# A change to a kernel

A Trainium2 kernel in Tile for eight cores. Each change is traced through the code before it is run; then its result is given, and at the end why.

## The inputs

From the reference program:

~~~python
kernel_name = 'mk_adaln_d1_jaxref_r8_b2aa2c'
~~~

The reference program's inputs, by name, type and shape, before any split over the cores:

~~~text
L0_attn_x: bfloat16 [32, 256, 128]
L0_attn_W_qkv: bfloat16 [3072, 128]
L0_attn_b_qkv: bfloat16 [3072]
L0_attn_W_o: bfloat16 [128, 1024]
L0_attn_b_o: bfloat16 [128]
L0_ffn_gate_weight: bfloat16 [32, 128]
L0_ffn_gate_bias: bfloat16 [32]
L0_ffn_w_gate: bfloat16 [32, 128, 64]
L0_ffn_w_up: bfloat16 [32, 128, 64]
L0_ffn_w_down: bfloat16 [32, 64, 128]
L0_ffn_shared_w_gate: bfloat16 [128, 64]
L0_ffn_shared_w_up: bfloat16 [128, 64]
L0_ffn_shared_w_down: bfloat16 [64, 128]
L0_ffn_anchor_w_gate: bfloat16 [16, 128, 32]
L0_ffn_anchor_w_up: bfloat16 [16, 128, 32]
L0_ffn_anchor_w_down: bfloat16 [16, 32, 128]
L0_c: bfloat16 [32, 128]
L0_wmod: bfloat16 [128, 768]
~~~

## The kernel

This version passes the check below.

~~~python
from contextlib import ExitStack
from concourse import mybir
from concourse.kernels.custom_comms.mesh import tile_mesh_allgather_device
F32 = mybir.dt.float32
BF16 = mybir.dt.bfloat16
ACT = mybir.ActivationFunctionType
ALU = mybir.AluOpType
AX = mybir.AxisListType
NEG = -1.0e30
def input_shard_spec():
    ax = ("core_a", "core_b", "hbm")
    return {"L0_attn_x": (ax, None, None), "L0_c": (ax, None)}
def kernel(tc, ins, outs):
    nc = tc.nc
    x, out = ins["L0_attn_x"], outs[0]
    rg = [list(range(8))]
    V, A, G = nc.vector, nc.scalar, nc.gpsimd
    def mm(o, lhsT, rhs, start, stop):
        nc.tensor.matmul(o, lhsT=lhsT, rhs=rhs, start=start, stop=stop, skip_group_check=True)
    es = ExitStack()
    with es:
        cp = es.enter_context(tc.sbuf_pool(name="const", bufs=1))
        wk = es.enter_context(tc.sbuf_pool(name="work", bufs=2))
        pt = es.enter_context(tc.sbuf_pool(name="pt", bufs=4))
        def ct(shape, dt, name):
            return cp.tile(shape, dt, name=name)
        X = ct([128, 8, 128], BF16, "X")
        xv = x.rearrange("b (p k) d -> p b (k d)", k=2)
        Xv = X[:].rearrange("p (b k) d -> p b (k d)", k=2)
        c4 = ct([4, 128], BF16, "c4")
        nc.scalar.dma_start(out=c4[:], in_=ins["L0_c"][:, :])
        A.preload_act_table_set("natural_log_exp_and_others")
        nc.sync.dma_start(out=Xv[:, 0], in_=xv[:, 0])
        wmod = ct([128, 768], BF16, "wmod")
        nc.sync.dma_start(out=wmod[:], in_=ins["L0_wmod"][:, :])
        Wn = ct([128, 8, 384], BF16, "Wn")
        wsrc = ins["L0_attn_W_qkv"].rearrange("(j p c) D -> p j (c D)", p=128, c=3)
        nc.scalar.dma_start(out=Wn[:, 0:4], in_=wsrc[:, 0:4])
        nc.sync.dma_start(out=Xv[:, 1], in_=xv[:, 1])
        b8 = ct([8, 384], BF16, "b8")
        nc.sync.dma_start(out=b8[:], in_=ins["L0_attn_b_qkv"].rearrange("(j e) -> j e", j=8))
        nc.sync.dma_start(out=Wn[:, 4:8], in_=wsrc[:, 4:8])
        cwB = ct([128, 20, 1024], BF16, "cwB")
        brow = cwB[0:1, 0:3].rearrange("o a b -> o (a b)")
        nc.sync.dma_start(out=brow, in_=ins["L0_attn_b_qkv"].rearrange("(o e) -> o e", o=1))
        nc.sync.dma_start(out=Xv[:, 2:4], in_=xv[:, 2:4])
        Won = ct([128, 1024], BF16, "Won")
        nc.sync.dma_start(out=Won[:], in_=ins["L0_attn_W_o"][:, :])
        borow = ct([1, 128], BF16, "borow")
        nc.sync.dma_start(out=borow[:], in_=ins["L0_attn_b_o"].rearrange("(o e) -> o e", o=1))
        gwn = ct([32, 128], BF16, "gwn")
        nc.sync.dma_start(out=gwn[:], in_=ins["L0_ffn_gate_weight"][:, :])
        gb16 = ct([128, 32], BF16, "gb16")
        nc.sync.dma_start(
            out=gb16[:],
            in_=ins["L0_ffn_gate_bias"].rearrange("(o e) -> o e", o=1).to_broadcast([128, 32]),
        )
        ones = ct([128, 128], BF16, "ones")
        V.memset(ones[:], 1.0)
        ident = ct([128, 128], BF16, "ident")
        G.memset(ident[:], 1.0)
        G.affine_select(
            out=ident[:], in_=ident[:], pattern=[[1, 128]], compare_op=ALU.is_equal,
            fill=0.0, base=0, channel_multiplier=-1,
        )
        eps1 = ct([128, 1], F32, "eps1")
        V.memset(eps1[:], 1e-5)
        eps2 = ct([128, 1], F32, "eps2")
        V.memset(eps2[:], 1.1920929e-07)
        mhalf = ct([128, 4], F32, "mhalf")
        V.memset(mhalf[:], -0.5)
        maskM = ct([128, 4, 128], BF16, "maskM")
        G.memset(maskM[:], 0.0)
        G.affine_select(
            out=maskM[:], in_=maskM[:], pattern=[[0, 4], [1, 128]], compare_op=ALU.is_ge,
            fill=NEG, base=0, channel_multiplier=-1,
        )
        WqT = ct([128, 8, 128], BF16, "WqT")
        WkT = ct([128, 8, 128], BF16, "WkT")
        WvT = ct([128, 8, 128], BF16, "WvT")
        wvf = WvT[:].rearrange("p a b -> p (a b)")
        WoTb = ct([128, 4, 8, 128], BF16, "WoTb")
        bcol = ct([128, 8], BF16, "bcol")
        bv = ct([128, 1024], BF16, "bv")
        G.memset(bv[:], 0.0)
        sel = ct([128, 128], BF16, "sel")
        V.memset(sel[:], 0.0)
        V.memset(sel[0:1, :], 1.0)
        mod = ct([128, 6, 4], F32, "mod")
        gaB = ct([128, 4, 128], BF16, "gaB")
        bob = ct([1, 4, 128], BF16, "bob")
        dgb = ct([128, 4, 128], BF16, "dgb")
        gwT = ct([128, 32], BF16, "gwT")
        nT = ct([128, 1024], BF16, "nT")
        qes = ExitStack()
        qkp = qes.enter_context(tc.sbuf_pool(name="qkp", bufs=1))
        qT = qkp.tile([128, 8, 1024], BF16, name="qT")
        kT = qkp.tile([128, 8, 1024], BF16, name="kT")
        X1 = ct([128, 8, 128], F32, "X1")
        h2T = ct([128, 1024], BF16, "h2T")
        cwT = ct([48, 1024], BF16, "cwT")
        outS = ct([128, 8, 128], BF16, "outS")
        cwd = nc.dram_tensor("cwd", [48, 1024], BF16)
        wg = ct([128, 42 * 64], BF16, "wg")
        wu = ct([128, 42 * 64], BF16, "wu")
        wd = ct([128, 21, 128], BF16, "wd")
        mps = es.enter_context(tc.psum_pool(name="mps", bufs=2))
        mcur = [mps]
        es2 = ExitStack()
        vps = es2.enter_context(tc.psum_pool(name="vps", bufs=1))
        def mtile(shape, dt, name="m"):
            return mcur[0].tile(shape, dt, name=name, tag="m")
        def rsqrt_act(o, i, scale, eps):
            A.activation(o, i, ACT.Ln, bias=eps, scale=scale)
            A.activation(o, o, ACT.Exp, scale=-0.5)
        scT = ct([128, 2, 4], BF16, "scT")
        def warm(n):
            ps = vps.tile([128, 4, 128], F32, name="vp")
            for _ in range(n):
                mm(ps[:], ones[:], ones[:].unsqueeze(1).to_broadcast([128, 4, 128]), True, True)
        def mod_a():
            cps = mtile([128, 4], BF16)
            nc.tensor.transpose(cps[:], c4[:], ident[0:4, 0:4])
            sg = wk.tile([128, 4], F32, name="sg")
            A.activation(sg[:], cps[:], ACT.Exp, scale=-1.0)
            V.tensor_scalar(sg[:], sg[:], 1.0, None, ALU.add)
            V.reciprocal(sg[:], sg[:])
            scf = wk.tile([128, 4], F32, name="scf")
            V.tensor_tensor(scf[:], sg[:], cps[:], ALU.mult)
            V.tensor_copy(scT[:, 0], scf[:])
            V.tensor_tensor(scT[:, 1], scf[:], scT[:, 0], ALU.subtract)
        def mod_b():
            mp = mtile([128, 6, 4], F32)
            for j in range(6):
                for v in range(2):
                    mm(mp[:, j], wmod[:, j * 128:(j + 1) * 128], scT[:, v], j == 0 and v == 0, v == 1)
            V.tensor_copy(mod[:], mp[:])
            cv = mod[:].rearrange("p (a c) b -> p a c b", a=2)[:, :, 1]
            V.tensor_scalar(cv, cv, 1.0, None, ALU.add)
        def gates():
            gv = mod[:].rearrange("p (a c) b -> p a c b", a=2)[:, :, 2]
            gc = ct([128, 2, 4], F32, "gc")
            sgn = ct([128, 2, 4], F32, "sgn")
            V.tensor_scalar(sgn[:], gv, 0.0, 2.0, ALU.is_ge, ALU.mult)
            V.tensor_scalar(sgn[:], sgn[:], -1.0, None, ALU.add)
            V.tensor_tensor(gc[:], gv, sgn[:], ALU.mult)
            V.scalar_tensor_tensor(gc[:], gc[:], 0.25, sgn[:], ALU.max, ALU.mult)
            dga = ct([128, 4, 128], BF16, "dga")
            for b in range(4):
                G.tensor_scalar(dga[:, b], ident[:], gc[:, 0, b:b + 1], 1.0, ALU.mult, ALU.mult)
            yield
            yield
            yield
            gp = mtile([128, 4, 128], F32)
            mm(gp[:], ones[:], dga[:], True, True)
            yield
            A.copy(gaB[:], gp[:])
            for b in range(4):
                G.tensor_scalar(dgb[:, b], ident[:], gc[:, 1, b:b + 1], 1.0, ALU.mult, ALU.mult)
            tp = mtile([128, 8, 128], BF16)
            for j in range(8):
                nc.tensor.transpose(tp[:, j], Won[:, j * 128:(j + 1) * 128], ident[:])
            woT = ct([128, 8, 128], BF16, "woT")
            yield
            A.copy(woT[:], tp[:])
            yield
            for b in range(4):
                G.tensor_tensor(WoTb[:, b], woT[:],
                                gaB[:, b].unsqueeze(1).to_broadcast([128, 8, 128]), ALU.mult)
                G.tensor_tensor(bob[:, b], borow[:], gaB[0:1, b], ALU.mult)
            tp = mtile([128, 32], BF16)
            nc.tensor.transpose(tp[:], gwn[:], ident[0:32, 0:32])
            V.tensor_copy(gwT[:], tp[:])
        def ln1(b):
            late = b >= 2
            st = wk.tile([128, 2, 6], F32, name="st")
            mv = wk.tile([128, 2, 2], F32, name="mv")
            for k in range(2):
                V.bn_stats(st[:, k], X[:, 2 * b + k])
            for k in range(2):
                V.bn_aggr(mv[:, k], st[:, k])
            rs = wk.tile([128, 2], F32, name="rs")
            if late:
                yield
                G.tensor_scalar(rs[:], mv[:, :, 1], 1e-5, 1.0, ALU.add, ALU.mult)
                G.tensor_tensor(rs[:], rs[:], mhalf[:, 0:2], ALU.pow)
            else:
                rsqrt_act(rs[:], mv[:, :, 1], 1.0, eps1[:])
            yield
            xh = wk.tile([128, 2, 128], BF16, name="xh")
            for k in range(2):
                (G if late else V).tensor_scalar(xh[:, k], X[:, 2 * b + k], mv[:, k, 0:1], rs[:, k:k + 1],
                                                 ALU.subtract, ALU.mult)
            yield
            if late:
                yield
            tp = mtile([128, 2, 128], BF16)
            for k in range(2):
                nc.tensor.transpose(tp[:, k], xh[:, k], ident[:])
            hT = wk.tile([128, 256], BF16, name="hT")
            hq = wk.tile([128, 256], BF16, name="hq")
            V.tensor_scalar(hT[:], tp[:].rearrange("p k t -> p (k t)"), mod[:, 1, b:b + 1], mod[:, 0, b:b + 1],
                            ALU.mult, ALU.add)
            (G if late else V).tensor_tensor(hq[:], hT[:], hT[:], ALU.mult)
            yield
            sq = mtile([128, 256], F32)
            mm(sq[:], ones[:], hq[:], True, True)
            rr = wk.tile([128, 256], F32, name="rr")
            rsqrt_act(rr[:], sq[:], 1.0 / 128, eps2[:])
            (G if late else V).tensor_tensor(
                nT[:, b * 256:b * 256 + 256].rearrange("f (p k) -> f k p", k=2),
                hT[:].rearrange("f (k p) -> f k p", k=2), rr[:].rearrange("f (k p) -> f k p", k=2), ALU.mult)
        def w_prep(c, W, g, eng):
            tp = mtile([128, 4, 128], BF16)
            for j in range(4):
                nc.tensor.transpose(tp[:, j], Wn[:, 4 * g + j, c * 128:(c + 1) * 128], ident[:])
            dst = W[:, 4 * g:4 * g + 4]
            if eng is A:
                A.copy(dst, tp[:])
            else:
                eng.tensor_copy(dst, tp[:])
        def bias_prep():
            tp = mtile([128, 8], BF16)
            nc.tensor.transpose(tp[:], b8[:].rearrange("j (p c) -> j c p", c=3)[:, 1], ident[0:8, 0:8])
            V.tensor_copy(bcol[:], tp[:])
        def wv_prep(g):
            tp = mtile([128, 4, 128], BF16)
            for j in range(4):
                nc.tensor.transpose(tp[:, j], Wn[:, 4 * g + j, 256:384], ident[:])
            wv = wvf.rearrange("p (g par j d) -> p g par j d", g=2, par=2, j=4)
            tv = tp[:].rearrange("p j (par d) -> p par j d", par=2)
            V.tensor_copy(wv[:, g], tv)
            bsrc = brow.rearrange("o (g j par d c) -> o g c par j d", g=2, j=4, par=2, c=3)
            bdst = bv[0:1, :].rearrange("o (g par j d) -> o g par j d", g=2, par=2, j=4)
            G.tensor_copy(bdst[:, g], bsrc[:, g, 2])
        def qk(b, jj, c):
            tsl = slice(b * 256, b * 256 + 256)
            W, dst = ((WqT, qT), (WkT, kT))[c]
            ps = mtile([128, 2, 256], F32)
            for i in range(2):
                mm(ps[:, i], W[:, 2 * jj + i], nT[:, tsl], True, True)
            d = dst[:, 2 * jj:2 * jj + 2, tsl]
            if c == 0:
                A.copy(d, ps[:])
            else:
                V.tensor_tensor(d, ps[:], bcol[:, 2 * jj:2 * jj + 2].unsqueeze(2).to_broadcast([128, 2, 256]),
                                ALU.add)
        units = [(b, g, par) for b in range(4) for g in range(2) for par in range(2)]
        st_ = {}
        def scores(u, half):
            b, g, par = units[u]
            P = slice(par * 64, par * 64 + 64)
            t0 = b * 256
            d = st_.setdefault(u, {})
            if half == 0:
                sp = d["sA"] = spA.tile([128, 2, 4, 128], F32, name="sA")
                nm = d["nA"] = pt.tile([128, 4], F32, name="nA")
                mm(sp[:, 0], ident[:], maskM[:], True, False)
                for i in range(4):
                    k0 = kT[P, 4 * g + i, t0:t0 + 128]
                    mm(sp[:, 0, i], k0, qT[P, 4 * g + i, t0:t0 + 128], False, True)
                    mm(sp[:, 1, i], k0, qT[P, 4 * g + i, t0 + 128:t0 + 256], i == 0, True)
                V.tensor_reduce(nm[:], sp[:].rearrange("p a i q -> p i a q"), AX.XY, ALU.max, negate=True)
            else:
                sp = d["sB"] = spB.tile([128, 4, 128], F32, name="sB")
                nm = d["nB"] = pt.tile([128, 4], F32, name="nB")
                mm(sp[:], ident[:], maskM[:], True, False)
                for i in range(4):
                    mm(sp[:, i], kT[P, 4 * g + i, t0 + 128:t0 + 256], qT[P, 4 * g + i, t0 + 128:t0 + 256],
                       False, True)
                V.tensor_reduce(nm[:], sp[:], AX.X, ALU.max, negate=True)
        def exps(u, half):
            d = st_[u]
            if half == 0:
                sm = d["sm"] = pt.tile([128, 8], F32, name="sm")
                P0 = d["P0"] = pt.tile([128, 4, 256], BF16, name="P0")
                for i in range(4):
                    A.activation(P0[:, i].rearrange("p (a q) -> p a q", a=2), d["sA"][:, 0:2, i], ACT.Exp,
                                 bias=d["nA"][:, i:i + 1], accum_out=sm[:, i:i + 1])
            else:
                sm = d["sm"]
                P1 = d["P1"] = pt.tile([128, 4, 128], BF16, name="P1")
                for i in range(4):
                    A.activation(P1[:, i], d["sB"][:, i], ACT.Exp, bias=d["nB"][:, i:i + 1],
                                 accum_out=sm[:, 4 + i:5 + i])
        def values(u):
            b, g, par = units[u]
            vp = vps.tile([128, 2, 256], F32, name="vp")
            vc = (2 * g + par) * 256
            t0 = b * 256
            mm(vp[:], sel[:], bv[:, vc:vc + 256].unsqueeze(1).to_broadcast([128, 2, 256]), True, False)
            for k in range(2):
                mm(vp[:, k], nT[:, t0 + k * 128:t0 + k * 128 + 128], wvf[:, vc:vc + 256], False, True)
            st_[u]["vp"] = vp
        def vscale(u):
            d = st_[u]
            r = pt.tile([128, 8], F32, name="r")
            V.reciprocal(r[:], d["sm"][:])
            Vs = pt.tile([128, 8, 64], BF16, name="Vs")
            V.tensor_tensor(Vs[:], d["vp"][:].rearrange("p k (i d) -> p (k i) d", d=64),
                            r[:].unsqueeze(2).to_broadcast([128, 8, 64]), ALU.mult)
            d["Vs"] = Vs
        zts = {}
        def zstep(u, ih, eng):
            b, g, _ = units[u]
            if b not in zts:
                zts[b] = wk.tile([128, 8, 256], BF16, name="zT")
            zp = mtile([128, 2, 256], F32)
            for par, uu in ((0, u - 1), (1, u)):
                P = slice(par * 64, par * 64 + 64)
                d = st_[uu]
                for j in range(2):
                    i = 2 * ih + j
                    mm(zp[P, j], d["Vs"][:, i], d["P0"][:, i], j == 0, False)
                    mm(zp[P, j, 128:256], d["Vs"][:, 4 + i], d["P1"][:, i], False, True)
            j0 = 4 * g + 2 * ih
            if eng is A:
                A.copy(zts[b][:, j0:j0 + 2], zp[:])
            else:
                V.tensor_copy(zts[b][:, j0:j0 + 2], zp[:])
        def outproj(b):
            zT = zts[b]
            yp = mtile([128, 2, 128], F32)
            for k in range(2):
                mm(yp[:, k], ident[:], X[:, 2 * b + k], k == 0, False)
                mm(yp[:, k], ones[0:1, :], bob[:, b], False, False)
                for j in range(8):
                    mm(yp[:, k], zT[:, j].rearrange("f (p k) -> f k p", k=2)[:, k], WoTb[:, b, j], False, j == 7)
            yield
            A.copy(X1[:, 2 * b:2 * b + 2], yp[:])
            yield
            src = X1[:, 2 * b:2 * b + 2]
            st = wk.tile([128, 2, 6], F32, name="st2")
            mv = wk.tile([128, 2, 2], F32, name="mv2")
            for k in range(2):
                V.bn_stats(st[:, k], src[:, k])
                V.bn_aggr(mv[:, k], st[:, k])
            rs = wk.tile([128, 2], F32, name="rs2")
            G.tensor_scalar(rs[:], mv[:, :, 1], 1e-5, 1.0, ALU.add, ALU.mult)
            G.tensor_tensor(rs[:], rs[:], mhalf[:, 0:2], ALU.pow)
            xh = wk.tile([128, 2, 128], BF16, name="xh2")
            for k in range(2):
                G.tensor_scalar(xh[:, k], src[:, k], mv[:, k, 0:1], rs[:, k:k + 1],
                                ALU.subtract, ALU.mult)
            yield
            yield
            tp = mtile([128, 2, 128], BF16)
            for k in range(2):
                nc.tensor.transpose(tp[:, k], xh[:, k], ident[:])
            V.tensor_scalar(h2T[:, b * 256:b * 256 + 256].rearrange("f (p k) -> f k p", k=2), tp[:],
                            mod[:, 4, b:b + 1], mod[:, 3, b:b + 1], ALU.mult, ALU.add)
            if b % 2:
                yield
                yield from router(b // 2)
        def router(hb):
            t0 = hb * 512
            lp = mtile([128, 4, 32], F32)
            for k in range(4):
                mm(lp[:, k], h2T[:, t0 + k * 128:t0 + (k + 1) * 128], gwT[:], k == 0, True)
            s = wk.tile([128, 4, 32], F32, name="s")
            yield
            if hb == 0:
                A.activation(s[:], lp[:], ACT.Exp, scale=-1.0)
                yield
                V.tensor_scalar(s[:], s[:], 1.0, None, ALU.add)
                V.reciprocal(s[:], s[:])
            else:
                A.activation(s[:], lp[:], ACT.Tanh, scale=0.5)
                yield
                V.tensor_scalar(s[:], s[:], 0.5, 0.5, ALU.mult, ALU.add)
            scb = wk.tile([128, 4, 4, 8], F32, name="scb")
            scf = scb[:].rearrange("p k a b -> p k (a b)")
            V.tensor_tensor(scf, s[:], gb16[:].unsqueeze(1).to_broadcast([128, 4, 32]), ALU.add)
            m8 = wk.tile([128, 4, 4, 8], F32, name="m8")
            for k in range(4):
                for a in range(4):
                    V.max(m8[:, k, a], scb[:, k, a])
                if k == 1:
                    yield
            gs = wk.tile([128, 4, 8], F32, name="gs")
            G.memset(gs[:], NEG)
            V.tensor_tensor(gs[:, :, 0:4], m8[:, :, :, 0], m8[:, :, :, 1], ALU.add)
            gm = wk.tile([128, 4, 8], F32, name="gm")
            for k in range(4):
                V.max(gm[:, k], gs[:, k])
            yield
            pen = wk.tile([128, 4, 4], F32, name="pen")
            V.tensor_tensor(pen[:], gs[:, :, 0:4], gm[:, :, 1:2].to_broadcast([128, 4, 4]), ALU.is_ge)
            V.tensor_scalar(pen[:], pen[:], -1.0, 1.0e30, ALU.add, ALU.mult)
            msk = wk.tile([128, 4, 4, 8], F32, name="msk")
            mskf = msk[:].rearrange("p k a b -> p k (a b)")
            V.tensor_tensor(
                msk[:].rearrange("p k a b -> p (k a) b"), scb[:].rearrange("p k a b -> p (k a) b"),
                pen[:].rearrange("p k a -> p (k a)").unsqueeze(2).to_broadcast([128, 16, 8]), ALU.add)
            t8 = wk.tile([128, 4, 8], F32, name="t8")
            for k in range(4):
                V.max(t8[:, k], mskf[:, k])
            w = wk.tile([128, 4, 32], F32, name="w")
            V.tensor_tensor(w[:], mskf, t8[:, :, 5:6].to_broadcast([128, 4, 32]), ALU.is_ge)
            V.tensor_tensor(w[:], w[:], s[:], ALU.mult)
            ws = wk.tile([128, 4], F32, name="ws")
            V.tensor_reduce(ws[:], w[:], AX.X, ALU.add)
            yield
            V.tensor_scalar(ws[:], ws[:], 1e-20, 5.0, ALU.add, ALU.mult)
            V.reciprocal(ws[:], ws[:])
            cw = wk.tile([128, 4, 48], BF16, name="cw")
            V.tensor_tensor(cw[:, :, 0:32], w[:], ws[:].unsqueeze(2).to_broadcast([128, 4, 32]), ALU.mult)
            oh = wk.tile([128, 4, 16, 2], F32, name="oh")
            V.tensor_tensor(oh[:].rearrange("p k a b -> p k (a b)"), mskf,
                            t8[:, :, 0:1].to_broadcast([128, 4, 32]), ALU.is_ge)
            oh2 = wk.tile([128, 4, 16], F32, name="oh2")
            V.tensor_tensor(oh2[:], oh[:, :, :, 0], oh[:, :, :, 1], ALU.max)
            V.tensor_scalar(cw[:, :, 32:48], oh2[:], 0.1, None, ALU.mult)
            yield
            tp = mtile([48, 4, 128], BF16)
            for k in range(4):
                nc.tensor.transpose(tp[:, k], cw[:, k], ident[:])
            hs = slice(t0, t0 + 512)
            V.tensor_copy(cwT[:, hs], tp[:].rearrange("p k t -> p (k t)"))
            nc.sync.dma_start(out=cwd[:, hs], in_=cwT[:, hs])
            ev = cwd[0:32, hs].rearrange("(m e) t -> e m t", e=2)
            for m0 in range(0, 16, 4):
                for e in range(2):
                    nc.sync.dma_start(out=cwB[e * 64:(e + 1) * 64, m0:m0 + 4, hs],
                                      in_=ev[e, m0:m0 + 4].unsqueeze(0).to_broadcast([64, 4, 512]))
            av = cwd[32:48, hs].rearrange("(m e) t -> e m t", e=4)
            for e in range(4):
                nc.sync.dma_start(out=cwB[e * 32:(e + 1) * 32, 16:20, hs],
                                  in_=av[e].unsqueeze(0).to_broadcast([32, 4, 512]))
        def moe_weights():
            V.tensor_copy(wg[0:1, 0:1], nT[0:1, 0:1])
            V.tensor_copy(wu[0:1, 0:1], nT[0:1, 0:1])
            V.tensor_copy(wd[0:1, 0:16, 0:1], nT[0:1, 0:16].unsqueeze(2))
            for t, n in ((wg, "gate"), (wu, "up")):
                nc.sync.dma_start(out=t[:, 0:2048].rearrange("h (e i) -> h e i", i=64),
                                  in_=ins["L0_ffn_w_" + n].rearrange("e h i -> h e i"))
                nc.sync.dma_start(out=t[:, 2048:2560].rearrange("h (e i) -> h e i", i=32),
                                  in_=ins["L0_ffn_anchor_w_" + n].rearrange("e h i -> h e i"))
                nc.sync.dma_start(out=t[:, 2560:2624], in_=ins["L0_ffn_shared_w_" + n][:, :])
            nc.sync.dma_start(out=wd[:, 0:16],
                              in_=ins["L0_ffn_w_down"].rearrange("(m e) i h -> (e i) m h", e=2))
            nc.sync.dma_start(out=wd[:, 16:20],
                              in_=ins["L0_ffn_anchor_w_down"].rearrange("(m e) i h -> (e i) m h", e=4))
            nc.sync.dma_start(out=wd[0:64, 20], in_=ins["L0_ffn_shared_w_down"][:, :])
        class Fill:
            def __init__(self):
                self.chains = []
            def add(self, g):
                self.chains.append(g)
            def step(self):
                for g in list(self.chains):
                    try:
                        next(g)
                    except StopIteration:
                        self.chains.remove(g)
            def flush(self):
                while self.chains:
                    self.step()
        fill = Fill()
        ET = mybir.EngineType
        man = es.enter_context(tc.manual_schedule(engines={ET.PE, ET.Activation, ET.DVE}))
        with tc.psum_pool(name="pro", bufs=5) as pro:
            mcur[0] = pro
            l0, l1 = ln1(0), ln1(1)
            warm(5)
            next(l0)
            mod_a()
            warm(3)
            next(l0)
            warm(1)
            next(l1)
            mod_b()
            warm(1)
            next(l0)
            w_prep(0, WqT, 0, A)
            next(l1)
            w_prep(1, WkT, 0, V)
            bias_prep()
            w_prep(0, WqT, 1, A)
            next(l0, None)
            warm(3)
            qk(0, 0, 0)
            qk(0, 0, 1)
            qk(0, 1, 0)
            qk(0, 1, 1)
            mcur[0] = mps
        spA = es2.enter_context(tc.psum_pool(name="spA", bufs=2, reuse_waits="tile"))
        spB = es2.enter_context(tc.psum_pool(name="spB", bufs=1, reuse_waits="tile"))
        scores(0, 0)
        scores(0, 1)
        w_prep(1, WkT, 1, V)
        scores(1, 0)
        moe_weights()
        qkw = [(b, 2 * g + i, c) for b in range(4) for g in range(2) for i in range(2) for c in range(2)][4:]
        def nqk(n):
            for _ in range(n):
                if qkw:
                    qk(*qkw.pop(0))
        starts = {0: lambda: ln1(2), 1: gates, 4: lambda: ln1(3)}
        for u in range(16):
            if u:
                scores(u, 1)
            exps(u, 0)
            if u == 0:
                next(l1)
                nqk(4)
                wv_prep(0)
                next(l1, None)
            else:
                nqk(4 if u == 1 else 2)
                vscale(u - 1)
            if u:
                fill.step()
            if u + 2 < 16:
                scores(u + 2, 0)
            if u == 0:
                wv_prep(1)
                warm(2)
            exps(u, 1)
            if u >= 2:
                zstep(u - 1 - u % 2, u % 2, A if u >= 14 else V)
            values(u)
            if u in starts:
                fill.add(starts[u]())
            if u in (5, 9, 13):
                fill.add(outproj((u - 5) // 4))
            else:
                fill.step()
        vscale(15)
        qes.close()
        es2.close()
        lp = es.enter_context(tc.sbuf_pool(name="late", bufs=1, reuse_waits="tile"))
        def fin():
            zstep(15, 0, A)
            zstep(15, 1, V)
            yield
            yield
            yield from outproj(3)
        fill.add(fin())
        every = [lp.tile([128, 8, 512], BF16, name=f"every{c}") for c in range(2)]
        def send(c):
            mine = outS[:, 4 * c:4 * c + 4].rearrange("p a b -> p (a b)")
            tile_mesh_allgather_device(tc, every[c][:], mine, "R p f -> S p R f", replica_groups=rg)
            for r in range(8):
                nc.sync.dma_start(
                    out=out[4 * r + 2 * c:4 * r + 2 * c + 2].rearrange("b (p k) d -> p b (k d)", k=2),
                    in_=every[c][:, r].rearrange("p (b a) -> p b a", b=2))
        lw = es.enter_context(tc.sbuf_pool(name="lw", bufs=6, reuse_waits="tile"))
        def warm2(n):
            ps = mtile([128, 4, 128], F32)
            for _ in range(n):
                mm(ps[:], ones[:], ones[:].unsqueeze(1).to_broadcast([128, 4, 128]), True, True)
        with tc.psum_pool(name="gup", bufs=2, reuse_waits="tile") as gp:
            items = [(c, m) for c in range(2) for m in [20] + list(range(20))]
            acc = {}
            def front(i):
                c, m = items[i]
                hs = slice(c * 512, c * 512 + 512)
                n = 64 if m == 20 else 128
                g_ = gp.tile([128, 512], F32, name="g_")
                u_ = gp.tile([128, 512], F32, name="u_")
                mm(g_[0:n], wg[:, m * 128:m * 128 + n], h2T[:, hs], True, True)
                mm(u_[0:n], wu[:, m * 128:m * 128 + n], h2T[:, hs], True, True)
                s_ = lw.tile([128, 512], BF16, name="s_")
                A.activation(s_[0:n], g_[0:n], ACT.Silu)
                return g_, u_, s_, n
            def mid(i, fr):
                c, m = items[i]
                hs = slice(c * 512, c * 512 + 512)
                g_, u_, s_, n = fr
                a_ = lw.tile([128, 512], BF16, name="a_")
                V.tensor_tensor(a_[0:n], u_[0:n], s_[0:n], ALU.mult)
                if m < 20:
                    a2 = lw.tile([128, 512], BF16, name="a2")
                    eng = G if m % 5 in (0, 2, 4) else V
                    eng.tensor_tensor(a2[:], a_[:], cwB[:, m, hs], ALU.mult)
                    a_ = a2
                return a_, n
            def back(i, am):
                c, m = items[i]
                a_, n = am
                if m == 20:
                    acc[c] = gp.tile([128, 512], F32, name="op")
                mm(acc[c][:], wd[0:n, m], a_[0:n], m == 20, m == 19)
                if m == 19:
                    fo = wk.tile([128, 512], BF16, name="fo")
                    A.copy(fo[:], acc[c][:])
                    fp = gp.tile([128, 4, 128], F32, name="op")
                    for t in range(4):
                        fv = fo[:, t // 2 * 256:t // 2 * 256 + 256].rearrange("f (p k) -> f k p", k=2)
                        mm(fp[:, t], fv[:, t % 2], dgb[:, 2 * c + t // 2], t == 0, True)
                    V.tensor_tensor(outS[:, 4 * c:4 * c + 4], fp[:], X1[:, 4 * c:4 * c + 4], ALU.add)
                    send(c)
            fr, am = {}, {}
            N = len(items)
            for i in range(N + 5):
                if i == 20:
                    fill.flush()
                if i < 4:
                    warm2(1)
                if i < N:
                    fr[i] = front(i)
                if 0 <= i - 1 < N:
                    am[i - 1] = mid(i - 1, fr.pop(i - 1))
                if i < 20:
                    fill.step()
                if 0 <= i - 5 < N:
                    back(i - 5, am.pop(i - 5))
~~~

## The check

Each version is built for the chip and then run in the instruction-level simulator with its race detector on. The run must end, and the outputs must be finite and agree with the reference within bounds. A version can fail by a data race, a semaphore race, a deadlock, NaN or inf, wrong values, a read of memory that it has not written, or a refusal by the build. The simulator fills memory that was never written with NaN and refuses most reads of bytes that still belong to an earlier tile. Tile gives a tile its slot at its first write; tiles of one tag take their slots in the order in which the code first writes them, while other ready work may be reordered; a deadlock over slots is found when the kernel is built.

## Change 1, to the kernel above

~~~diff
--- before.py
+++ after.py
@@ -150,18 +150,17 @@
                 G.tensor_scalar(dga[:, b], ident[:], gc[:, 0, b:b + 1], 1.0, ALU.mult, ALU.mult)
             yield
             yield
-            yield
+            yield 2
             gp = mtile([128, 4, 128], F32)
             mm(gp[:], ones[:], dga[:], True, True)
-            yield
             A.copy(gaB[:], gp[:])
             for b in range(4):
                 G.tensor_scalar(dgb[:, b], ident[:], gc[:, 1, b:b + 1], 1.0, ALU.mult, ALU.mult)
+            yield 2
             tp = mtile([128, 8, 128], BF16)
             for j in range(8):
                 nc.tensor.transpose(tp[:, j], Won[:, j * 128:(j + 1) * 128], ident[:])
             woT = ct([128, 8, 128], BF16, "woT")
-            yield
             A.copy(woT[:], tp[:])
             yield
             for b in range(4):
@@ -202,7 +201,7 @@
             V.tensor_scalar(hT[:], tp[:].rearrange("p k t -> p (k t)"), mod[:, 1, b:b + 1], mod[:, 0, b:b + 1],
                             ALU.mult, ALU.add)
             (G if late else V).tensor_tensor(hq[:], hT[:], hT[:], ALU.mult)
-            yield
+            yield 2
             sq = mtile([128, 256], F32)
             mm(sq[:], ones[:], hq[:], True, True)
             rr = wk.tile([128, 256], F32, name="rr")
@@ -326,7 +325,6 @@
                 mm(yp[:, k], ones[0:1, :], bob[:, b], False, False)
                 for j in range(8):
                     mm(yp[:, k], zT[:, j].rearrange("f (p k) -> f k p", k=2)[:, k], WoTb[:, b, j], False, j == 7)
-            yield
             A.copy(X1[:, 2 * b:2 * b + 2], yp[:])
             yield
             src = X1[:, 2 * b:2 * b + 2]
@@ -350,7 +348,7 @@
             V.tensor_scalar(h2T[:, b * 256:b * 256 + 256].rearrange("f (p k) -> f k p", k=2), tp[:],
                             mod[:, 4, b:b + 1], mod[:, 3, b:b + 1], ALU.mult, ALU.add)
             if b % 2:
-                yield
+                yield 2
                 yield from router(b // 2)
         def router(hb):
             t0 = hb * 512
@@ -358,7 +356,6 @@
             for k in range(4):
                 mm(lp[:, k], h2T[:, t0 + k * 128:t0 + (k + 1) * 128], gwT[:], k == 0, True)
             s = wk.tile([128, 4, 32], F32, name="s")
-            yield
             if hb == 0:
                 A.activation(s[:], lp[:], ACT.Exp, scale=-1.0)
                 yield
@@ -445,14 +442,16 @@
         class Fill:
             def __init__(self):
                 self.chains = []
-            def add(self, g):
-                self.chains.append(g)
-            def step(self):
-                for g in list(self.chains):
+            def add(self, g, slot=None):
+                self.chains.append([g, slot])
+            def step(self, slot=None):
+                for c in list(self.chains):
+                    if slot and c[1] and c[1] != slot:
+                        continue
                     try:
-                        next(g)
+                        c[1] = next(c[0])
                     except StopIteration:
-                        self.chains.remove(g)
+                        self.chains.remove(c)
             def flush(self):
                 while self.chains:
                     self.step()
@@ -496,36 +495,36 @@
             for _ in range(n):
                 if qkw:
                     qk(*qkw.pop(0))
-        starts = {0: lambda: ln1(2), 1: gates, 4: lambda: ln1(3)}
-        for u in range(16):
-            if u:
+        exps(0, 0)
+        nqk(2)
+        next(l1)
+        exps(0, 1)
+        nqk(2)
+        scores(1, 1)
+        wv_prep(0)
+        next(l1, None)
+        scores(2, 0)
+        values(0)
+        wv_prep(1)
+        starts = {1: lambda: ln1(2), 2: gates, 5: lambda: ln1(3)}
+        for u in range(1, 16):
+            if u > 1:
                 scores(u, 1)
+            fill.step(1)
             exps(u, 0)
-            if u == 0:
-                next(l1)
-                nqk(4)
-                wv_prep(0)
-                next(l1, None)
-            else:
-                nqk(4 if u == 1 else 2)
-                vscale(u - 1)
-            if u:
-                fill.step()
+            nqk(2)
+            vscale(u - 1)
+            if u in starts:
+                fill.add(starts[u]())
+            fill.step(2)
             if u + 2 < 16:
                 scores(u + 2, 0)
-            if u == 0:
-                wv_prep(1)
-                warm(2)
             exps(u, 1)
             if u >= 2:
                 zstep(u - 1 - u % 2, u % 2, A if u >= 14 else V)
             values(u)
-            if u in starts:
-                fill.add(starts[u]())
             if u in (5, 9, 13):
-                fill.add(outproj((u - 5) // 4))
-            else:
-                fill.step()
+                fill.add(outproj((u - 5) // 4), 2)
         vscale(15)
         qes.close()
         es2.close()
~~~

### Trace

1. Hunks, in order.
- `gates`: the third `yield` becomes `yield 2`. The yield between the `gp` matmul and `A.copy(gaB[:], gp[:])` goes, a `yield 2` comes before the `Won` transposes, and the yield before `A.copy(woT...)` goes. Touches PSUM tag "m", `gaB`, `dgb`, `woT`.
- `ln1`: `yield 2` before `sq` (tag "m", `rr`, `nT`).
- `outproj`: the yield between the `yp` matmuls and `A.copy(X1...)` goes; `yield 2` comes before the router.
- `router`: the yield between the `lp` matmuls and the activation goes.
- `Fill`: chains become `[g, slot]`, and `step(slot)` skips a chain whose slot differs.
- Main loop: unit 0 is peeled off, `warm(2)` is dropped, starts move to 1, 2, 5, `nqk(4)` at u=1 becomes 2, and the steps are moved. Touches spA, spB, vps, `qT`, `kT`, `nT`, `wvf`, `bv`.

2. `Fill` mechanics. `c[1] = next(c[0])` stores None for a plain yield, so such a chain runs on either slot; 2 means it runs only on `step(2)`. Can a chain starve? `step()` has slot None, so `if slot and ...` is false and all chains run; `flush` therefore ends. `self.chains.remove(c)` removes the right pair, because the generators compare by identity. `yield from router(...)` passes the router's values through.

3. Peeled unit 0. Before it stand `scores(0, 0)`, `scores(0, 1)`, `w_prep(1, WkT, 1, V)` and `scores(1, 0)`. `exps(0, 0)` reads `d["sA"]` and `d["nA"]`, both made. `qkw` after `[4:]` begins qk(0,2,0), (0,2,1), (0,3,0), (0,3,1); the two `nqk(2)` take exactly these, and they need nT of batch 0, finished in the prologue by `next(l0, None)`. `exps(0, 1)` comes before `scores(1, 1)`, so the single spB slot has all its readers issued before its next writer. `scores(2, 0)` is unit (0,1,0), which reads `qT` and `kT` at `4 * g + i`, 4 to 7: all four qk calls precede it, and its spA slot was last read in `exps(0, 0)`.

4. Is `values(0)` too early, with `wv_prep(1)` now after it? `vc = (2 * g + par) * 256` = 0, so it reads columns 0:256 of `wvf` and `bv`. `wv_prep(0)` writes `wv[:, 0]`, columns 0:512, and the same range of `bv` row 0; the other rows come from `G.memset(bv[:], 0.0)`. `wv_prep(1)` writes 512:1024, first read in `values(2)`. The question closes on that index.

5. l1. Two `next(l1)` run in the prologue; the third makes `hT` and `hq`, and the fourth `next(l1, None)` writes nT columns 256:512. The first qk of batch 1 is at u=1, afterwards.

6. Does the reduced qk supply keep ahead of scores? 24 calls remain at u=1, two per trip, so the last go at u=12. `scores(u + 2, 0)` follows `nqk(2)`. Unit 4 at u=2 needs 4 calls, and 4 are done. Unit 6 at u=4 needs 8 and has 8. Unit 8 at u=6 needs 12 and has 12; unit 12 at u=10 needs 20 and has 20; unit 14 at u=12 needs 24 and has 24. The margin is zero, yet it meets the need each time, since the last pair is issued just above the scores.

7. That moves nT deadlines: batch 2 is first read by qk at u=5, batch 3 at u=9. ln1(2) is added at u=1 before `step(2)`: u=1 s2 statistics; u=2 s1 `rs`, s2 `xh`; u=3 s1 the empty segment, s2 `tp`, `hT`, `hq`, yielding 2; u=4 s1 skipped, s2 writes nT. The u=5 read follows. ln1(3), added at u=5, goes through the same pattern and writes nT at u=8 s2, before u=9. Both hold, each write in the trip before its first read.

8. gates, added at u=2: s2 `gc`, `dga`; u=3 s1 empty, s2 yields 2; u=4 s1 skipped, s2 `gaB`, `dgb`; u=5 s1 skipped, s2 `woT`; u=6 s1 writes `WoTb`, `bob`, `gwT`. outproj(0) is added at the end of u=5 with slot 2. Would it run at u=6 s1 ahead of those writes? Its slot 2 makes `step(1)` skip it, and its first segment runs at u=6 s2. Its zT is complete as well: zstep(1,0), (1,1), (3,0), (3,1) run at u=2..5.

9. Later outprojs. outproj(0) copies X1 at u=6 s2 and writes h2T at u=8 s1. outproj(1): u=10 s2 copy, u=11 s1 statistics, s2 empty, u=12 s1 h2T and yield 2, u=12 s2 router matmul and Exp. The router's segments run u=13 s1, s2, u=14 s1, s2, and u=15 s1 writes `cwT` and issues the cwB DMAs. So cwB for c=0 is traced before any `mid`. outproj(2), added at u=13 after zstep(11,1), copies X1 at u=14 s2, and its h2T comes at i=0 of the MoE loop. fin then runs outproj(3) and router(1) from i=2 on, with `fill.flush()` at i=20; `front(21)` is the first to read h2T columns 512:1024. Ordering holds.

10. Slot cycles under the fixed PE, ACT and DVE order. Tag "m" has two slots in mps. Each mtile of a chain is now evacuated in the segment that writes it: `gp`, `tp`, `sq`, `yp`, `lp`; so are `zp` and qk's `ps`. No "m" tile is held over a yield, fewer than before. vps has one slot: `values(u)` follows `vscale(u - 1)`, which at u=1 reads the vp of the peeled `values(0)`. spA: `scores(u + 2, 0)` follows `exps(u, 0)`. spB: `scores(u, 1)` for u≥2 follows `exps(u - 1, 1)`. pt, 4 slots: P0 of unit 4 is written at u=4, and the last use of unit 0's is zstep(1,1) at u=3. zT, 2 slots: the third is written at u=10, after outproj(0) read the first at u=6; the fourth at u=14, after u=10. Every wait points at earlier code.

11. PSUM flags and collisions. The Trainium skill says a `first_mm` clears the `has_written` bits of the whole bank over the written quadrants, so of two groups open at once in one bank and quadrant that both use `first_mm`, the first would lose sums. No start flag was altered, and each tile is filled without a yield inside it. `A.copy` directly behind its matmul crosses engines, which Tile's dependency tracking orders.

12. Operands, dtypes and space: no new instruction form and no new tile. The dropped `warm(2)` wrote a vp that nobody read.

13. Weighing. Nothing found fails. The riskiest accesses are outproj(0)'s read of `WoTb` and `bob`, closed by `fill.add(outproj((u - 5) // 4), 2)` with gates ending at u=6 s1, and scores(u+2, 0) with its zero margin, closed by `nqk(2)` above it. The forecast is a pass; the remaining doubt is about scheduling of the GpSimd and DMA work, which is not fixed by code order.

Verdict before the run: it passes the check (chance of passing: 91 in 100).

### Result

The version passed the check.

## Why change 1 passed

A near version deadlocked:

~~~text
concourse.bass_interp.DeadlockException: Deadlock detected!
Tile m_637 (needed by I-638, InstMatmult from kernel.py::19) is waiting for a slot of tag 'm' (without tag= or offset=, a tile's tag is its name) of pool 'mps' (bufs=2); all of that tag's slots are held by m_627, m_629.
If the tiles on a line above must be live at the same time, raise bufs= for their tag or give some of them another tag.
Core 0, ins I-639, InstMatmult from kernel.py::19 deadlocked waiting for instruction I-638, InstMatmult from kernel.py::19 to start in instruction I-639
[cut]
~~~

From that version to this one (the hunks that bear on the fault; 4 others are left out):

~~~diff
--- before.py
+++ after.py
@@ -151,16 +151,15 @@
             yield
             yield
-            yield
+            yield 2
             gp = mtile([128, 4, 128], F32)
             mm(gp[:], ones[:], dga[:], True, True)
-            yield
             A.copy(gaB[:], gp[:])
             for b in range(4):
                 G.tensor_scalar(dgb[:, b], ident[:], gc[:, 1, b:b + 1], 1.0, ALU.mult, ALU.mult)
+            yield 2
             tp = mtile([128, 8, 128], BF16)
             for j in range(8):
                 nc.tensor.transpose(tp[:, j], Won[:, j * 128:(j + 1) * 128], ident[:])
             woT = ct([128, 8, 128], BF16, "woT")
-            yield
             A.copy(woT[:], tp[:])
             yield
@@ -203,9 +202,7 @@
                             ALU.mult, ALU.add)
             (G if late else V).tensor_tensor(hq[:], hT[:], hT[:], ALU.mult)
-            yield
+            yield 2
             sq = mtile([128, 256], F32)
             mm(sq[:], ones[:], hq[:], True, True)
-            if late:
-                yield
             rr = wk.tile([128, 256], F32, name="rr")
             rsqrt_act(rr[:], sq[:], 1.0 / 128, eps2[:])
@@ -448,12 +443,14 @@
             def __init__(self):
                 self.chains = []
-            def add(self, g):
-                self.chains.append(g)
-            def step(self):
-                for g in list(self.chains):
+            def add(self, g, slot=None):
+                self.chains.append([g, slot])
+            def step(self, slot=None):
+                for c in list(self.chains):
+                    if slot and c[1] and c[1] != slot:
+                        continue
                     try:
-                        next(g)
+                        c[1] = next(c[0])
                     except StopIteration:
-                        self.chains.remove(g)
+                        self.chains.remove(c)
             def flush(self):
                 while self.chains:
@@ -514,5 +511,5 @@
             if u > 1:
                 scores(u, 1)
-            fill.step()
+            fill.step(1)
             exps(u, 0)
             nqk(2)
@@ -520,5 +517,5 @@
             if u in starts:
                 fill.add(starts[u]())
-            fill.step()
+            fill.step(2)
             if u + 2 < 16:
                 scores(u + 2, 0)
~~~

Tag "m" has two slots in `mps`, and PE, ACT and DVE run in traced order under `tc.manual_schedule(engines={ET.PE, ET.Activation, ET.DVE})`. An "m" tile kept across a `yield` occupies a slot while the main loop traces `nqk(2)`, whose `qk` takes another. Two such tiles at once leave none.

The near version did that. Counting its segments, with the `starts` of this version, which no printed hunk changes, at u=4 the first `fill.step()` runs `ln1(2)` to its `sq` matmul, stopped by `if late: yield`, and `gates` to its `gp` matmul, stopped by the next `yield`. `nqk(2)` follows. Its matmul waits for a slot, but `rsqrt_act(rr[:], sq[:], ...)` and `A.copy(gaB[:], gp[:])`, which free the slots, are traced only in the second step, behind `qk`'s own `A.copy` on ACT. The message shows m_637 waiting with both slots held by m_627 and m_629; likely these are `sq` and `gp`, as it does not name them.

Here both readers directly follow their matmuls, so neither tile outlives its segment, and `yield 2` with `step(1)`/`step(2)` puts both after `nqk(2)`. In the earlier passing kernel `sq` was read in its own segment, so it was not held beside `gp`. The rule comes from the code and message; no skill page is needed.

On a chip. No chip run of this version is shown, and a pass in the simulator leaves that open.

The trace in hindsight. The forecast was right. Step 10 decided it: "No "m" tile is held over a yield" is the property whose lack stopped the near version. Recounted: `ln1(2)` writes nT at u=4 in the second step and the first batch 2 `qk` is at u=5; `gates` ends at u=6 in the first step; 24 `qk` calls remain at u=1 and the last go at u=12, each pair ahead of the scores that need it. The pass settles, for the simulator, the doubt left in step 13 about GpSimd and DMA scheduling. No step rested on left-out lines.

To carry over. When generator chains are interleaved with a main loop under a fixed engine order, count at each resume point how many tiles of a shared PSUM tag are held across a yield, and check that a slot remains for whatever the loop allocates before the chains resume.
